# A change to a kernel

A Trainium2 kernel in raw Bass. Each change is traced through the code before it is run; then its result is given, and at the end why.

## The inputs

From the reference program:

~~~python
kernel_name = 'mk_adj_preln_d2_adj_r2_c9d73a'
~~~

The reference program's inputs, by name, type and shape:

~~~text
x: float32 [8, 1024, 384]
adj: float32 [8, 1024, 1024]
L0_gnn_Wq: float32 [384, 384]
L0_gnn_bq: float32 [384]
L0_gnn_Wk: float32 [384, 384]
L0_gnn_bk: float32 [384]
L0_gnn_Wv: float32 [384, 384]
L0_gnn_bv: float32 [384]
L0_gnn_beta: float32 []
L1_gnn_Wq: float32 [384, 384]
L1_gnn_Wk: float32 [384, 384]
L1_gnn_Wv: float32 [384, 384]
L1_gnn_bv: float32 [384]
L1_gnn_Wo: float32 [384, 384]
L1_gnn_bo: float32 [384]
~~~

## The kernel

This version passes the check below.

~~~python
from contextlib import ExitStack
import concourse.bass as bass
from concourse import mybir
F32 = mybir.dt.float32
F32R = mybir.dt.float32r
ALU = mybir.AluOpType
ACT = mybir.ActivationFunctionType
P = 128
B, N, D, H = 8, 1024, 384, 12
HD = D // H
NT = N // P
KD = D // P
HG = P // HD
HALF = 512
GROUPS = B * KD
CHUNK = 256
CHUNKS = N // CHUNK
QT = CHUNK // P
TILES = CHUNKS * HG * QT
CT = HG * QT
TRAIL = 4
LATE = 2
SLOTS = GROUPS * CHUNKS + LATE
EPS = 1e-5
MASKED = -9.0e15
BIG = 3.0e38
GONE = -1.0e30
TINY = 1.0e-30
class Scratch:
    def __init__(self, nc):
        self.q = nc.dram_tensor("q_parts", [GROUPS, 2, P, N], F32).ap()
        self.k = nc.dram_tensor("k_parts", [GROUPS, 2, P, N], F32).ap()
        self.v = nc.dram_tensor("v_rows", [GROUPS, P, NT * P], F32).ap()
        self.o = nc.dram_tensor("attended_t", [SLOTS, P, CHUNK], F32).ap()
        self.x1 = nc.dram_tensor("x_between", [B, N, D], F32).ap()
class Mem:
    def __init__(self, nc, ctx, tag):
        self.nc, self.ctx, self.tag = nc, ctx, tag
        self.holds = self.sem("holds")
    def hold(self, eng, sem, value):
        eng.wait_ge(sem, value)
        eng.sem_inc(self.holds, 1)
    def sb(self, name, shape, dt=F32):
        return self.ctx.enter_context(self.nc.sbuf_tensor(f"{name}_{self.tag}", shape, dt))
    def ps(self, name, shape):
        return self.ctx.enter_context(self.nc.psum_tensor(f"{name}_{self.tag}", shape, F32))
    def sem(self, name):
        return self.ctx.enter_context(self.nc.semaphore(f"{name}_{self.tag}"))
def project(nc, layer, x_in, ident_in, wq_in, wk_in, wv_in, bq_in, bk_in, bv_in, scratch):
    q_scale = float(HD) ** -0.5 if layer == 0 else float(D) ** -0.5
    UNITS = 2 * KD * 2
    with ExitStack() as ctx:
        m = Mem(nc, ctx, f"project{layer}")
        ident = m.sb("ident", [P, P])
        w = m.sb("w", [P, 3, KD, D])
        qk_bias = m.sb("qk_bias", [P, 2, KD])
        v_bias = m.sb("v_bias", [P, D])
        x = m.sb("x", [P, NT, D])
        att = m.sb("att", [P, KD * CHUNKS, CHUNK])
        h = m.sb("h", [P, NT, D])
        stats = m.sb("stats", [P, NT, 6])
        moments = m.sb("moments", [P, NT, 2])
        var = m.sb("var", [P, NT])
        std = m.sb("std", [P, NT])
        rstd = m.sb("rstd", [P, NT])
        h_t = m.sb("h_t", [P, KD, N])
        full = m.sb("full", [P, 2, HALF])
        high = m.sb("high", [P, 2, HALF], F32R)
        low = m.sb("low", [P, 2, HALF], F32R)
        v_out = m.sb("v_out", [P, 2, D])
        turn_ps = m.ps("turn_ps", [P, 2, HALF])
        att_ps = m.ps("att_ps", [P, 2, HALF])
        qk_ps = m.ps("qk_ps", [P, 2, HALF])
        v_ps = m.ps("v_ps", [P, 2, HALF])
        consts_in = m.sem("consts_in")
        x_loaded = m.sem("x_loaded")
        att_loaded = m.sem("att_loaded")
        x_free = m.sem("x_free")
        att_turned = m.sem("att_turned")
        x_added = m.sem("x_added")
        x1_stored = m.sem("x1_stored")
        stats_done = m.sem("stats_done")
        moments_done = m.sem("moments_done")
        var_ready = m.sem("var_ready")
        std_ready = m.sem("std_ready")
        rstd_ready = m.sem("rstd_ready")
        h_ready = m.sem("h_ready")
        h_turned = m.sem("h_turned")
        h_t_ready = m.sem("h_t_ready")
        qk_done = m.sem("qk_done")
        full_ready = m.sem("full_ready")
        high_ready = m.sem("high_ready")
        low_ready = m.sem("low_ready")
        qk_stored = [m.sem(f"qk_stored{i}") for i in range(2)]
        v_done = m.sem("v_done")
        v_ready = m.sem("v_ready")
        v_stored = [m.sem(f"v_stored{i}") for i in range(2)]
        N_CONSTS = 4 + (3 if layer == 0 else 1)
        block = ctx.enter_context(nc.Block())
        @block.sync
        def _(sp):
            for t, src in enumerate((wq_in, wk_in, wv_in)):
                sp.dma_start(w[:, t], src.rearrange("(c p) n -> p c n", p=P)).then_inc(consts_in, 16)
            sp.dma_start(ident[:], ident_in).then_inc(consts_in, 16)
            sp.dma_start(v_bias[:], bv_in.partition_broadcast(P)).then_inc(consts_in, 16)
            if layer == 0:
                sp.dma_start(qk_bias[:, 0, :], bq_in).then_inc(consts_in, 16)
                sp.dma_start(qk_bias[:, 1, :], bk_in).then_inc(consts_in, 16)
            with sp.Fori(0, B) as b:
                if layer == 1:
                    m.hold(sp, x_added, (b + 1) * NT)
                    sp.dma_start(scratch.x1[bass.ds(b, 1)].rearrange("a (t p) d -> p (a t) d", p=P), x[:]).then_inc(x1_stored, 16)
                for u in range(UNITS):
                    tensor, fg, half = u // (2 * KD), u // 2 % KD, u % 2
                    dst = (scratch.q, scratch.k)[tensor]
                    for part, tile, ready in ((0, high, high_ready), (1, low, low_ready)):
                        m.hold(sp, ready, b * UNITS + u + 1)
                        sp.dma_start(dst[bass.ds(b * KD + fg, 1), part, :, half * HALF:(half + 1) * HALF].rearrange("a p n -> (a p) n"),
                                     tile[:, u % 2].bitcast(F32)).then_inc(qk_stored[u % 2], 16)
                for t in range(NT):
                    m.hold(sp, v_ready, b * NT + t + 1)
                    sp.dma_start(scratch.v[bass.ds(b * KD, KD), :, t * P:(t + 1) * P].rearrange("g p f -> p g f"),
                                 v_out[:, t % 2].rearrange("p (g f) -> p g f", g=KD)).then_inc(v_stored[t % 2], 16)
            for i in range(2):
                sp.wait_ge(qk_stored[i], 32 * (UNITS // 2 * B + 1))
                sp.wait_ge(v_stored[i], 16 * (NT // 2 * B + 1))
            if layer == 1:
                sp.wait_ge(x1_stored, 16 * (B + 1))
        @block.gpsimd
        def _(pool):
            pool.nop().then_inc(x_free, NT)
            for i in range(2):
                pool.nop().then_inc(qk_stored[i], 32)
                pool.nop().then_inc(v_stored[i], 16)
            if layer == 1:
                pool.nop().then_inc(x1_stored, 16)
            with pool.Fori(0, B) as b:
                pool.wait_ge(x_free, NT * (b + 1))
                if layer == 1:
                    pool.wait_ge(x1_stored, 16 * (b + 1))
                pool.dma_start(x[:], x_in[bass.ds(b, 1)].rearrange("a (t p) d -> p (a t) d", p=P)).then_inc(x_loaded, 16)
                if layer == 1:
                    pool.dma_start(att[:], scratch.o[bass.ds(b * (KD * CHUNKS) + LATE, KD * CHUNKS)].rearrange("s p n -> p s n")).then_inc(att_loaded, 16)
        @block.scalar
        def _(act):
            with act.Fori(0, B) as b:
                act.wait_ge(var_ready, b + 1)
                nc.scalar.activation(std[:], var[:], ACT.Sqrt).then_inc(std_ready, 1)
                for t in range(NT):
                    act.wait_ge(h_turned, b * NT + t + 1)
                    nc.scalar.activation(h_t[:, :, t * P:(t + 1) * P], turn_ps[:, t % 2, 0:D].rearrange("p (c n) -> p c n", c=KD),
                                         ACT.Relu).then_inc(h_t_ready, 1)
                for u in range(UNITS):
                    act.wait_ge(full_ready, b * UNITS + u + 1)
                    act.wait_ge(qk_stored[u % 2], 32 * (b * (UNITS // 2) + u // 2 + 1))
                    nc.scalar.activation(high[:, u % 2], full[:, u % 2], ACT.Copy).then_inc(high_ready, 1)
        @block.vector
        def _(dve):
            dve.wait_ge(consts_in, 16 * N_CONSTS)
            with dve.Fori(0, B) as b:
                dve.wait_ge(x_loaded, 16 * (b + 1))
                if layer == 1:
                    for t in range(NT):
                        dve.wait_ge(att_turned, b * NT + t + 1)
                        nc.vector.tensor_tensor(x[:, t], x[:, t], att_ps[:, t % 2, 0:D], ALU.add).then_inc(x_added, 1)
                for t in range(NT):
                    if layer == 1:
                        dve.wait_ge(x_added, b * NT + t + 1)
                    nc.vector.bn_stats(stats[:, t], x[:, t]).then_inc(stats_done, 1)
                for t in range(NT):
                    m.hold(dve, stats_done, b * NT + t + 1)
                    nc.vector.bn_aggr(moments[:, t], stats[:, t]).then_inc(moments_done, 1)
                dve.wait_ge(moments_done, (b + 1) * NT)
                nc.vector.tensor_scalar(var[:], moments[:, :, 1], EPS, None, ALU.add).then_inc(var_ready, 1)
                dve.wait_ge(std_ready, b + 1)
                nc.vector.reciprocal(rstd[:], std[:]).then_inc(rstd_ready, 1)
                dve.wait_ge(rstd_ready, b + 1)
                for t in range(NT):
                    nc.vector.tensor_scalar(h[:, t], x[:, t], moments[:, t, 0:1], rstd[:, t:t + 1], ALU.subtract, ALU.mult).then_inc(h_ready, 1)
                dve.wait_ge(h_ready, (b + 1) * NT)
                dve.nop().then_inc(x_free, NT)
                for u in range(UNITS):
                    tensor, fg = u // (2 * KD), u // 2 % KD
                    dve.wait_ge(qk_done, b * UNITS + u + 1)
                    dve.wait_ge(qk_stored[u % 2], 32 * (b * (UNITS // 2) + u // 2 + 1))
                    bias = qk_bias[:, tensor, fg:fg + 1] if layer == 0 else 0.0
                    nc.vector.tensor_scalar(full[:, u % 2], qk_ps[:, u % 2], bias, 1.0 if tensor else q_scale,
                                            ALU.add, ALU.mult).then_inc(full_ready, 1)
                    dve.wait_ge(high_ready, b * UNITS + u + 1)
                    nc.vector.tensor_tensor(low[:, u % 2], full[:, u % 2], high[:, u % 2].bitcast(F32), ALU.subtract).then_inc(low_ready, 1)
                for t in range(NT):
                    dve.wait_ge(v_done, b * NT + t + 1)
                    dve.wait_ge(v_stored[t % 2], 16 * (b * (NT // 2) + t // 2 + 1))
                    nc.vector.tensor_tensor(v_out[:, t % 2], v_ps[:, t % 2, 0:D], v_bias[:], ALU.add).then_inc(v_ready, 1)
        @block.tensor
        def _(pe):
            pe.wait_ge(consts_in, 16 * N_CONSTS)
            with pe.Fori(0, B) as b:
                if layer == 1:
                    pe.wait_ge(att_loaded, 16 * (b + 1))
                    for t in range(NT):
                        if t >= 2:
                            pe.wait_ge(x_added, b * NT + t - 1)
                        for g in range(KD):
                            last = nc.tensor.transpose(att_ps[:, t % 2, g * P:(g + 1) * P],
                                                       att[:, g * CHUNKS + t // QT, (t % QT) * P:(t % QT + 1) * P], ident[:])
                        last.then_inc(att_turned, 1)
                for t in range(NT):
                    pe.wait_ge(h_ready, b * NT + t + 1)
                    if t >= 2:
                        pe.wait_ge(h_t_ready, b * NT + t - 1)
                    for c in range(KD):
                        last = nc.tensor.transpose(turn_ps[:, t % 2, c * P:(c + 1) * P], h[:, t, c * P:(c + 1) * P], ident[:])
                    last.then_inc(h_turned, 1)
                pe.wait_ge(h_t_ready, (b + 1) * NT)
                for u in range(UNITS):
                    tensor, fg, half = u // (2 * KD), u // 2 % KD, u % 2
                    if u >= 2:
                        pe.wait_ge(full_ready, b * UNITS + u - 1)
                    for c in range(KD):
                        last = nc.tensor.matmul(qk_ps[:, u % 2], w[:, tensor, c, fg * P:(fg + 1) * P],
                                                h_t[:, c, half * HALF:(half + 1) * HALF], start=(c == 0), stop=(c == KD - 1))
                    last.then_inc(qk_done, 1)
                for t in range(NT):
                    if t >= 2:
                        pe.wait_ge(v_ready, b * NT + t - 1)
                    for c in range(KD):
                        last = nc.tensor.matmul(v_ps[:, t % 2, 0:D], h_t[:, c, t * P:(t + 1) * P], w[:, 2, c, :],
                                                start=(c == 0), stop=(c == KD - 1))
                    last.then_inc(v_done, 1)
def attend(nc, layer, adj_in, ident_in, beta_in, scratch):
    with ExitStack() as ctx:
        m = Mem(nc, ctx, f"attend{layer}")
        ident = m.sb("ident", [P, P])
        ones = m.sb("ones", [P, HD])
        beta = m.sb("beta", [P, 1])
        q_st = m.sb("q_st", [P, HG, N], F32R)
        k_st = m.sb("k_st", [P, HG, N], F32R)
        v_now = m.sb("v_now", [P, NT, P])
        v_kept = m.sb("v_kept", [P, NT, P])
        bias = m.sb("bias", [P, NT, N])
        rows = m.sb("rows", [P, 4, N])
        neg_max = m.sb("neg_max", [P, TILES])
        if layer == 0:
            adj = m.sb("adj", [P, QT, N])
            masked = m.sb("masked", [P, N])
            shift = neg_max
        else:
            spare = m.sb("spare", [P, N])
            neg_min = m.sb("neg_min", [P, TILES])
            max_zero = m.sb("max_zero", [P, TILES])
            all_zero = m.sb("all_zero", [P, TILES])
            shift = m.sb("shift", [P, TILES])
        probs = m.sb("probs", [P, 2, HG, NT, CHUNK])
        pairs = m.sb("pairs", [P, 2, HG, NT // 2, CHUNK])
        sums_inv = m.sb("sums_inv", [P, 2, CHUNK])
        out_t = m.sb("out_t", [P, 2, CHUNK])
        s_ps = m.ps("s_ps", [P, 2, N])
        t_ps = m.ps("t_ps", [P, 2, HALF])
        o_ps = m.ps("o_ps", [P, 2, HALF])
        consts_in = m.sem("consts_in")
        inited = m.sem("inited")
        qk_loaded = [m.sem(f"qk_loaded{j}") for j in range(HG)]
        adj_loaded = [m.sem(f"adj_loaded{c}") for c in range(CHUNKS)]
        v_loaded = m.sem("v_loaded")
        v_copied = m.sem("v_copied")
        scored = m.sem("scored")
        negated = m.sem("negated")
        checked = m.sem("checked")
        max_zero_ready = m.sem("max_zero_ready")
        all_zero_ready = m.sem("all_zero_ready")
        shift_ready = m.sem("shift_ready") if layer else negated
        score_read = checked if layer else negated
        shifted_ready = m.sem("shifted_ready")
        turned = m.sem("turned")
        exp_done = m.sem("exp_done")
        paired = m.sem("paired")
        pv_done = m.sem("pv_done")
        masked_ready = m.sem("masked_ready")
        weighted = m.sem("weighted")
        bias_ready = m.sem("bias_ready")
        adj_used = m.sem("adj_used")
        sums_ready = m.sem("sums_ready")
        inv_ready = m.sem("inv_ready")
        out_ready = m.sem("out_ready")
        out_stored = [m.sem(f"out_stored{i}") for i in range(2)]
        QK_IN = 16 * 8
        block = ctx.enter_context(nc.Block())
        @block.sync
        def _(sp):
            def load_qk(r, j):
                heads = slice(j * HD, (j + 1) * HD)
                for row, part in enumerate((0, 0, 1, 1)):
                    sp.dma_start(q_st[row * HD:(row + 1) * HD, j].bitcast(F32),
                                 scratch.q[bass.ds(r, 1), part, heads, :].rearrange("a p n -> (a p) n")).then_inc(qk_loaded[j], 16)
                for row, part in enumerate((0, 1, 0, 1)):
                    sp.dma_start(k_st[row * HD:(row + 1) * HD, j].bitcast(F32),
                                 scratch.k[bass.ds(r, 1), part, heads, :].rearrange("a p n -> (a p) n")).then_inc(qk_loaded[j], 16)
            def load_adj(b, c):
                dst = adj[:] if layer == 0 else bias[:, c * QT:(c + 1) * QT]
                sp.dma_start(dst, adj_in[bass.ds(b, 1), c * CHUNK:(c + 1) * CHUNK, :].rearrange("a (t p) n -> p (a t) n", p=P)).then_inc(adj_loaded[c], 16)
            def load_v(r):
                sp.dma_start(v_now[:], scratch.v[bass.ds(r, 1)].rearrange("a p (t f) -> (a p) t f", t=NT)).then_inc(v_loaded, 16)
            def store(n, i):
                m.hold(sp, out_ready, n + 2)
                sp.dma_start(scratch.o[bass.ds(n, 1)].rearrange("a p n -> (a p) n"), out_t[:, i]).then_inc(out_stored[i], 16)
            def group(r, next_r, refill):
                for c in range(CHUNKS):
                    if c == CHUNKS - 1:
                        for j in range(HG // 2):
                            m.hold(sp, scored, r * TILES + c * CT + (j + 1) * QT)
                            load_qk(next_r, j)
                    store(r * CHUNKS + c, c % 2)
                    if c == CHUNKS - 1:
                        for j in range(HG // 2, HG):
                            m.hold(sp, scored, r * TILES + c * CT + (j + 1) * QT)
                            load_qk(next_r, j)
                    if refill is not None:
                        this_b, next_b = refill
                        if layer == 0:
                            m.hold(sp, adj_used, (this_b + 1) * CHUNKS + c)
                        else:
                            m.hold(sp, score_read, r * TILES + (c + 1) * CT + layer)
                        load_adj(next_b, c)
                m.hold(sp, pv_done, r * CHUNKS + CHUNKS - 2 + LATE + 1)
                m.hold(sp, v_copied, r + 2)
                load_v(next_r)
            sp.dma_start(ident[:], ident_in).then_inc(consts_in, 16)
            sp.dma_start(beta[:], beta_in.partition_broadcast(P)).then_inc(consts_in, 16)
            for c in range(CHUNKS):
                if c == 1:
                    for j in range(HG):
                        load_qk(0, j)
                    load_v(0)
                if layer == 0 and c:
                    m.hold(sp, adj_used, c)
                load_adj(0, c)
            with sp.Fori(0, B - 1) as b:
                with sp.Fori(0, KD - 1) as g:
                    group(b * KD + g, b * KD + g + 1, None)
                group(b * KD + KD - 1, b * KD + KD, (b, b + 1))
            for r in range(GROUPS - KD, GROUPS):
                group(r, min(r + 1, GROUPS - 1), (B - 1, B - 1) if r == GROUPS - 1 else None)
            for i in range(LATE):
                store(GROUPS * CHUNKS + i, i)
            for i in range(2):
                sp.wait_ge(out_stored[i], 16 * (SLOTS // 2 + 1))
            for j in range(HG):
                sp.wait_ge(qk_loaded[j], QK_IN * (GROUPS + 1))
            for c in range(CHUNKS):
                sp.wait_ge(adj_loaded[c], 16 * (B + 1))
            sp.wait_ge(v_loaded, 16 * (GROUPS + 1))
        @block.gpsimd
        def _(pool):
            nc.gpsimd.memset(probs[:, 0, :, 0], 1.0).then_inc(inited, 1)
            nc.gpsimd.memset(v_kept[:], 0.0).then_inc(inited, 1)
            nc.gpsimd.memset(ones[:], 1.0).then_inc(inited, 1)
            nc.gpsimd.memset(probs[:, 1], 1.0).then_inc(inited, 1)
            nc.gpsimd.memset(pairs[:], 2.0).then_inc(inited, 1)
            with pool.Fori(0, GROUPS) as r:
                for t in range(TILES):
                    m.hold(pool, shift_ready, r * TILES + t + 1)
                    nc.gpsimd.tensor_scalar(rows[:, t % 4], rows[:, t % 4], -1.0, shift[:, t:t + 1],
                                            ALU.mult, ALU.add).then_inc(shifted_ready, 1)
        @block.scalar
        def _(act):
            act.nop().then_inc(exp_done, 2 * TRAIL)
            for i in range(2):
                act.nop().then_inc(out_stored[i], 16)
            with act.Fori(0, GROUPS) as r:
                for t in range(TILES):
                    c, j, u = t // CT, t // QT % HG, t % QT
                    if t % CT == 0:
                        act.wait_ge(pv_done, r * CHUNKS + c - 2 + LATE + 1)
                    for half in range(2):
                        keys = slice(half * NT // 2, (half + 1) * NT // 2)
                        act.wait_ge(turned, (r * TILES + t) * 2 + half + 1)
                        nc.scalar.activation(probs[:, c % 2, j, keys, u * P:(u + 1) * P],
                                             t_ps[:, half].rearrange("p (k n) -> p k n", k=NT // 2), ACT.Exp).then_inc(exp_done, 1)
        @block.vector
        def _(dve):
            def make_bias(b, c):
                dve.wait_ge(adj_loaded[c], 16 * (b + 1))
                for u in range(QT):
                    n = (b * CHUNKS + c) * QT + u
                    dve.wait_ge(bias_ready, n + 1)
                    nc.vector.tensor_scalar(masked[:], adj[:, u], 0.0, MASKED, ALU.is_le, ALU.mult).then_inc(masked_ready, 1)
                    dve.wait_ge(masked_ready, n + 1)
                    nc.vector.tensor_scalar(adj[:, u], adj[:, u], 0.0, beta[:, 0:1], ALU.max, ALU.mult).then_inc(weighted, 1)
                    dve.wait_ge(weighted, n + 1)
                    nc.vector.tensor_tensor(bias[:, c * QT + u], adj[:, u], masked[:], ALU.add).then_inc(bias_ready, 1)
                dve.wait_ge(bias_ready, (b * CHUNKS + c + 1) * QT + 1)
                dve.nop().then_inc(adj_used, 1)
            def finish(n, n_half, i):
                dve.wait_ge(pv_done, n + 1)
                nc.vector.reciprocal(sums_inv[:, i], o_ps[:, i, CHUNK:]).then_inc(inv_ready, 1)
                dve.wait_ge(inv_ready, n + 1)
                dve.wait_ge(out_stored[i], 16 * (n_half + 1))
                nc.vector.tensor_tensor(out_t[:, i], o_ps[:, i, 0:CHUNK], sums_inv[:, i], ALU.mult).then_inc(out_ready, 1)
            def group(b, r, refill_b):
                for t in range(TILES):
                    c, qi = t // CT, t // CT * QT + t % QT
                    n = r * TILES + t
                    if layer == 1 and t % CT == 0:
                        dve.wait_ge(adj_loaded[c], 16 * (b + 1))
                    m.hold(dve, scored, n + 1)
                    nc.vector.tensor_tensor_reduce(out=rows[:, t % 4], in0=s_ps[:, t % 2], in1=bias[:, qi], scale=-1.0, scalar=BIG,
                                                   op0=ALU.add, op1=ALU.min, accum_out=neg_max[:, t:t + 1]).then_inc(negated, 1)
                    if layer == 1:
                        dve.wait_ge(negated, n + 1)
                        m.hold(dve, checked, n + 1)
                        nc.vector.tensor_tensor_reduce(out=spare[:], in0=s_ps[:, t % 2], in1=bias[:, qi], scale=-1.0, scalar=-BIG,
                                                       op0=ALU.add, op1=ALU.max, accum_out=neg_min[:, t:t + 1]).then_inc(checked, 1)
                        nc.vector.tensor_scalar(max_zero[:, t:t + 1], neg_max[:, t:t + 1], 0.0, GONE, ALU.is_equal, ALU.mult).then_inc(max_zero_ready, 1)
                        dve.wait_ge(checked, n + 2)
                        dve.wait_ge(max_zero_ready, n + 1)
                        nc.vector.scalar_tensor_tensor(all_zero[:, t:t + 1], neg_min[:, t:t + 1], 0.0, max_zero[:, t:t + 1],
                                                       ALU.is_equal, ALU.mult).then_inc(all_zero_ready, 1)
                        dve.wait_ge(all_zero_ready, n + 1)
                        nc.vector.tensor_tensor(shift[:, t:t + 1], all_zero[:, t:t + 1], neg_max[:, t:t + 1], ALU.add).then_inc(shift_ready, 1)
                    if t % QT == 1:
                        before = (t - TRAIL) % TILES
                        buf, j = before // CT % 2, before // QT % HG
                        dve.wait_ge(exp_done, 2 * (n + 1))
                        nc.vector.tensor_tensor(pairs[:, buf, j], probs[:, buf, j, 0:NT // 2], probs[:, buf, j, NT // 2:], ALU.add).then_inc(paired, 1)
                    if t % CT == 3:
                        finish(r * CHUNKS + c, r * (CHUNKS // 2) + c // 2, c % 2)
                    if t == 2 * CT:
                        dve.wait_ge(v_loaded, 16 * (r + 1))
                        dve.wait_ge(pv_done, r * CHUNKS - 1 + LATE + 1)
                        nc.vector.tensor_copy(v_kept[:], v_now[:]).then_inc(v_copied, 1)
                    if refill_b is not None and layer == 0 and t % CT == CT - 1:
                        dve.wait_ge(negated, n + 1)
                        make_bias(refill_b, c)
            dve.nop().then_inc(bias_ready, 1)
            dve.nop().then_inc(out_ready, 1)
            dve.nop().then_inc(v_copied, 1)
            dve.nop().then_inc(checked, 1)
            dve.wait_ge(consts_in, 32)
            dve.wait_ge(inited, 5)
            if layer == 0:
                for c in range(CHUNKS):
                    make_bias(0, c)
            with dve.Fori(0, B) as b:
                with dve.Fori(0, KD - 1) as g:
                    group(b, b * KD + g, None)
                group(b, b * KD + KD - 1, b + 1)
            for j in range(HG - TRAIL // QT, HG):
                dve.wait_ge(exp_done, 2 * (GROUPS * TILES + TRAIL))
                nc.vector.tensor_tensor(pairs[:, 1, j], probs[:, 1, j, 0:NT // 2], probs[:, 1, j, NT // 2:], ALU.add).then_inc(paired, 1)
            for i in range(LATE):
                n = GROUPS * CHUNKS + i
                finish(n, n // 2, i)
        @block.tensor
        def _(pe):
            def score(t, n):
                c, j, u = t // CT, t // QT % HG, t % QT
                queries = slice((c * QT + u) * P, (c * QT + u + 1) * P)
                for half in range(2):
                    last = nc.tensor.matmul(s_ps[:, t % 2, half * HALF:(half + 1) * HALF], q_st[:, j, queries],
                                            k_st[:, j, half * HALF:(half + 1) * HALF], start=True, stop=True)
                last.then_inc(scored, 1)
            def values(i, v, kt):
                for j in range(HG):
                    last = nc.tensor.matmul(o_ps[j * HD:(j + 1) * HD, i, 0:CHUNK], v[:, kt, j * HD:(j + 1) * HD],
                                            probs[:, i, j, kt], start=(kt == 0), stop=(kt == NT - 1), skip_group_check=True)
                return last
            def sums(i, kp):
                for j in range(HG):
                    last = nc.tensor.matmul(o_ps[j * HD:(j + 1) * HD, i, CHUNK:], ones[:], pairs[:, i, j, kp],
                                            start=False, stop=(kp == NT // 2 - 1), skip_group_check=True)
                return last
            pe.wait_ge(inited, 5)
            pe.wait_ge(consts_in, 32)
            values(0, v_kept, 0)
            sums(0, 0).then_inc(pv_done, 1)
            for t in range(2):
                pe.wait_ge(qk_loaded[t // QT], QK_IN)
                score(t, t)
            with pe.Fori(0, GROUPS) as r:
                for t in range(TILES):
                    c = t // CT
                    n = r * TILES + t
                    ahead = t + 2
                    if ahead % TILES < CT and ahead % QT == 0:
                        pe.wait_ge(qk_loaded[ahead % TILES // QT], QK_IN * (r + 1 + ahead // TILES))
                    pe.wait_ge(score_read, n + 1 + layer)
                    score(ahead % TILES, n + 2)
                    pe.wait_ge(shifted_ready, n + 1)
                    for half in range(2):
                        pe.wait_ge(exp_done, (n + TRAIL - 1) * 2 + half + 1)
                        for k in range(NT // 2):
                            kt = half * NT // 2 + k
                            last = nc.tensor.transpose(t_ps[:, half, k * P:(k + 1) * P], rows[:, t % 4, kt * P:(kt + 1) * P], ident[:])
                        last.then_inc(turned, 1)
                    if t % CT == 0:
                        pe.wait_ge(exp_done, 2 * (n + TRAIL))
                        pe.wait_ge(out_ready, r * CHUNKS + c + 1)
                        if c == 0:
                            pe.wait_ge(v_copied, r + 1)
                        if c == 1:
                            pe.wait_ge(v_loaded, 16 * (r + 1))
                    kt = t % CT
                    values((c + 1) % 2, v_now if c else v_kept, kt)
                    if kt >= NT // 2:
                        if kt == NT // 2:
                            pe.wait_ge(paired, (r * CHUNKS + c) * HG + HG // 2)
                        last = sums((c + 1) % 2, kt - NT // 2)
                    if kt == NT - 1:
                        last.then_inc(pv_done, 1)
            pe.wait_ge(exp_done, 2 * (GROUPS * TILES + TRAIL))
            pe.wait_ge(out_ready, GROUPS * CHUNKS + 1)
            pe.wait_ge(v_copied, GROUPS + 1)
            for kt in range(NT):
                values(1, v_kept, kt)
            pe.wait_ge(paired, GROUPS * CHUNKS * HG + HG // 2)
            for kp in range(NT // 2):
                last = sums(1, kp)
            last.then_inc(pv_done, 1)
def finish(nc, wo_in, bo_in, scratch, out):
    with ExitStack() as ctx:
        m = Mem(nc, ctx, "finish")
        w = m.sb("w", [P, KD, D])
        bo = m.sb("bo", [P, D])
        x = m.sb("x", [P, 2, NT, D])
        att = m.sb("att", [P, 2, KD * CHUNKS, CHUNK])
        y_ps = m.ps("y_ps", [P, 2, HALF])
        consts_in = m.sem("consts_in")
        loaded = [m.sem(f"loaded{i}") for i in range(2)]
        biased = m.sem("biased")
        multiplied = m.sem("multiplied")
        added = m.sem("added")
        stored = [m.sem(f"stored{i}") for i in range(2)]
        block = ctx.enter_context(nc.Block())
        @block.sync
        def _(sp):
            sp.dma_start(w[:], wo_in.rearrange("(c p) n -> p c n", p=P)).then_inc(consts_in, 16)
            sp.dma_start(bo[:], bo_in.partition_broadcast(P)).then_inc(consts_in, 16)
            def load(b, i):
                sp.dma_start(x[:, i], scratch.x1[bass.ds(b, 1)].rearrange("a (t p) d -> p (a t) d", p=P)).then_inc(loaded[i], 16)
                sp.dma_start(att[:, i], scratch.o[bass.ds(b * (KD * CHUNKS) + LATE, KD * CHUNKS)].rearrange("s p n -> p s n")).then_inc(loaded[i], 16)
            for i in range(2):
                load(i, i)
            for b in range(B):
                i = b % 2
                sp.wait_ge(added, (b + 1) * NT)
                sp.dma_start(out[b].rearrange("(t p) d -> p t d", p=P), x[:, i]).then_inc(stored[i], 16)
                if b + 2 < B:
                    sp.wait_ge(stored[i], 16 * (b // 2 + 1))
                    load(b + 2, i)
            for i in range(2):
                sp.wait_ge(stored[i], 16 * (B // 2))
        @block.vector
        def _(dve):
            dve.wait_ge(consts_in, 32)
            with dve.Fori(0, B, 2) as b0:
                for i in range(2):
                    dve.wait_ge(loaded[i], 32 * (b0 // 2 + 1))
                    for t in range(NT):
                        n = (b0 + i) * NT + t
                        nc.vector.tensor_tensor(x[:, i, t], x[:, i, t], bo[:], ALU.add).then_inc(biased, 1)
                        dve.wait_ge(multiplied, n + 1)
                        dve.wait_ge(biased, n + 1)
                        nc.vector.tensor_tensor(x[:, i, t], x[:, i, t], y_ps[:, t % 2, 0:D], ALU.add).then_inc(added, 1)
        @block.tensor
        def _(pe):
            pe.wait_ge(consts_in, 32)
            dummy = None
            for b in range(B):
                i = b % 2
                pe.wait_ge(loaded[i], 32 * (b // 2 + 1))
                for t in range(NT):
                    n = b * NT + t
                    if n >= 2:
                        pe.wait_ge(added, n - 1)
                    for g in range(KD):
                        last = nc.tensor.matmul(y_ps[:, t % 2, 0:D], att[:, i, g * CHUNKS + t // QT, (t % QT) * P:(t % QT + 1) * P],
                                                w[:, g, :], start=(g == 0), stop=(g == KD - 1))
                    last.then_inc(multiplied, 1)
def build(nc, x, adj, wq0, bq0, wk0, bk0, wv0, bv0, beta, wq1, wk1, wv1, bv1, wo1, bo1, ident, out):
    scratch = Scratch(nc)
    project(nc, 0, x, ident, wq0, wk0, wv0, bq0, bk0, bv0, scratch)
    attend(nc, 0, adj, ident, beta, scratch)
    project(nc, 1, x, ident, wq1, wk1, wv1, None, None, bv1, scratch)
    attend(nc, 1, adj, ident, beta, scratch)
    finish(nc, wo1, bo1, scratch, out)
def kernel(**inputs):
    import numpy as np
    import concourse.bacc as bacc
    from concourse.bass_utils import run_bass_kernel_spmd
    a = {k: np.asarray(v) for k, v in inputs.items()}
    arrays = {
        "x": a["x"], "adj": a["adj"],
        "wq0": a["L0_gnn_Wq"], "bq0": a["L0_gnn_bq"].reshape(KD, P).T, "wk0": a["L0_gnn_Wk"], "bk0": a["L0_gnn_bk"].reshape(KD, P).T,
        "wv0": a["L0_gnn_Wv"], "bv0": a["L0_gnn_bv"], "beta": a["L0_gnn_beta"].reshape(1),
        "wq1": a["L1_gnn_Wq"].T, "wk1": a["L1_gnn_Wk"].T, "wv1": a["L1_gnn_Wv"].T, "bv1": a["L1_gnn_bv"],
        "wo1": a["L1_gnn_Wo"].T, "bo1": a["L1_gnn_bo"],
        "ident": np.eye(P, dtype=np.float32),
    }
    arrays = {f"in_{k}": np.ascontiguousarray(v) for k, v in arrays.items()}
    nc = bacc.Bacc("TRN2", target_bir_lowering=False, num_devices=1)
    args = [nc.dram_tensor(k, v.shape, mybir.dt.from_np(v.dtype), kind="ExternalInput").ap() for k, v in arrays.items()]
    args.append(nc.dram_tensor("out_y", (B, N, D), F32, kind="ExternalOutput").ap())
    build(nc, *args)
    r = run_bass_kernel_spmd(nc, [arrays], core_ids=[0])
    return r.results[0]["out_y"]
~~~

## The check

Each version is built for the chip and then run in the instruction-level simulator with its race detector on. The run must end, and the outputs must be finite and agree with the reference within bounds. A version can fail by a data race, a semaphore race, a deadlock, NaN or inf, wrong values, a read of memory that it has not written, or a refusal by the build. The simulator fills memory that was never written with NaN and refuses most reads of bytes that still belong to an earlier tile.

## Change 1, to the kernel above

~~~diff
--- before.py
+++ after.py
@@ -18,6 +18,9 @@
 QT = CHUNK // P
 TILES = CHUNKS * HG * QT
 CT = HG * QT
+BIAS_STEPS = ((), (0,), (1,), (2,), (3, 4), (5,), (), ())
+INVERT_AT = 2
+DIVIDE_AT = 5
 TRAIL = 4
 LATE = 2
 SLOTS = GROUPS * CHUNKS + LATE
@@ -243,7 +246,7 @@
         neg_max = m.sb("neg_max", [P, TILES])
         if layer == 0:
             adj = m.sb("adj", [P, QT, N])
-            masked = m.sb("masked", [P, N])
+            masked = m.sb("masked", [P, QT, N])
             shift = neg_max
         else:
             spare = m.sb("spare", [P, N])
@@ -253,7 +256,7 @@
             shift = m.sb("shift", [P, TILES])
         probs = m.sb("probs", [P, 2, HG, NT, CHUNK])
         pairs = m.sb("pairs", [P, 2, HG, NT // 2, CHUNK])
-        sums_inv = m.sb("sums_inv", [P, 2, CHUNK])
+        undivided = m.sb("undivided", [P, 2, HALF])
         out_t = m.sb("out_t", [P, 2, CHUNK])
         s_ps = m.ps("s_ps", [P, 2, N])
         t_ps = m.ps("t_ps", [P, 2, HALF])
@@ -276,12 +279,12 @@
         exp_done = m.sem("exp_done")
         paired = m.sem("paired")
         pv_done = m.sem("pv_done")
+        positive_ready = m.sem("positive_ready")
+        sign_ready = m.sem("sign_ready")
         masked_ready = m.sem("masked_ready")
-        weighted = m.sem("weighted")
         bias_ready = m.sem("bias_ready")
-        adj_used = m.sem("adj_used")
-        sums_ready = m.sem("sums_ready")
         inv_ready = m.sem("inv_ready")
+        taken = m.sem("taken")
         out_ready = m.sem("out_ready")
         out_stored = [m.sem(f"out_stored{i}") for i in range(2)]
         QK_IN = 16 * 8
@@ -302,9 +305,12 @@
             def load_v(r):
                 sp.dma_start(v_now[:], scratch.v[bass.ds(r, 1)].rearrange("a p (t f) -> (a p) t f", t=NT)).then_inc(v_loaded, 16)
             def store(n, i):
-                m.hold(sp, out_ready, n + 2)
+                m.hold(sp, out_ready, n + LATE + 1)
                 sp.dma_start(scratch.o[bass.ds(n, 1)].rearrange("a p n -> (a p) n"), out_t[:, i]).then_inc(out_stored[i], 16)
             def group(r, next_r, refill):
+                if refill is not None and layer == 0:
+                    m.hold(sp, bias_ready, (refill[0] + 1) * CHUNKS * QT)
+                    load_adj(refill[1], 0)
                 for c in range(CHUNKS):
                     if c == CHUNKS - 1:
                         for j in range(HG // 2):
@@ -317,11 +323,12 @@
                             load_qk(next_r, j)
                     if refill is not None:
                         this_b, next_b = refill
-                        if layer == 0:
-                            m.hold(sp, adj_used, (this_b + 1) * CHUNKS + c)
-                        else:
+                        if layer == 1:
                             m.hold(sp, score_read, r * TILES + (c + 1) * CT + layer)
-                        load_adj(next_b, c)
+                            load_adj(next_b, c)
+                        elif c < CHUNKS - 1:
+                            m.hold(sp, bias_ready, ((this_b + 1) * CHUNKS + c + 1) * QT)
+                            load_adj(next_b, c + 1)
                 m.hold(sp, pv_done, r * CHUNKS + CHUNKS - 2 + LATE + 1)
                 m.hold(sp, v_copied, r + 2)
                 load_v(next_r)
@@ -333,7 +340,7 @@
                         load_qk(0, j)
                     load_v(0)
                 if layer == 0 and c:
-                    m.hold(sp, adj_used, c)
+                    sp.wait_ge(bias_ready, c * QT)
                 load_adj(0, c)
             with sp.Fori(0, B - 1) as b:
                 with sp.Fori(0, KD - 1) as g:
@@ -352,6 +359,10 @@
             sp.wait_ge(v_loaded, 16 * (GROUPS + 1))
         @block.gpsimd
         def _(pool):
+            def divide(n, n_half, i):
+                pool.wait_ge(inv_ready, n * 2 + 2)
+                pool.wait_ge(out_stored[i], 16 * (n_half + 1))
+                nc.gpsimd.tensor_tensor(out_t[:, i], undivided[:, i, 0:CHUNK], undivided[:, i, CHUNK:], ALU.mult).then_inc(out_ready, 1)
             nc.gpsimd.memset(probs[:, 0, :, 0], 1.0).then_inc(inited, 1)
             nc.gpsimd.memset(v_kept[:], 0.0).then_inc(inited, 1)
             nc.gpsimd.memset(ones[:], 1.0).then_inc(inited, 1)
@@ -362,12 +373,31 @@
                     m.hold(pool, shift_ready, r * TILES + t + 1)
                     nc.gpsimd.tensor_scalar(rows[:, t % 4], rows[:, t % 4], -1.0, shift[:, t:t + 1],
                                             ALU.mult, ALU.add).then_inc(shifted_ready, 1)
+                    if t % CT == DIVIDE_AT:
+                        c = t // CT
+                        divide(r * CHUNKS + c, r * (CHUNKS // 2) + c // 2, c % 2)
+            for i in range(LATE):
+                n = GROUPS * CHUNKS + i
+                divide(n, n // 2, i)
         @block.scalar
         def _(act):
-            act.nop().then_inc(exp_done, 2 * TRAIL)
-            for i in range(2):
-                act.nop().then_inc(out_stored[i], 16)
-            with act.Fori(0, GROUPS) as r:
+            def bias_part(b, c, step):
+                u, op = step // 3, step % 3
+                n = (b * CHUNKS + c) * QT + u
+                if op == 0:
+                    act.wait_ge(adj_loaded[c], 16 * (b + 1))
+                    nc.scalar.activation(adj[:, u], adj[:, u], ACT.Relu).then_inc(positive_ready, 1)
+                elif op == 1:
+                    act.wait_ge(positive_ready, n + 1)
+                    nc.scalar.activation(masked[:, u], adj[:, u], ACT.Sign).then_inc(sign_ready, 1)
+                else:
+                    act.wait_ge(sign_ready, n + 1)
+                    nc.scalar.activation(masked[:, u], masked[:, u], ACT.Copy, bias=MASKED, scale=-MASKED).then_inc(masked_ready, 1)
+            def take(n, i):
+                act.wait_ge(pv_done, n + 1)
+                act.wait_ge(out_ready, n + LATE - 1)
+                nc.scalar.activation(undivided[:, i], o_ps[:, i], ACT.Copy).then_inc(taken, 1)
+            def group(r, refill_b):
                 for t in range(TILES):
                     c, j, u = t // CT, t // QT % HG, t % QT
                     if t % CT == 0:
@@ -377,26 +407,38 @@
                         act.wait_ge(turned, (r * TILES + t) * 2 + half + 1)
                         nc.scalar.activation(probs[:, c % 2, j, keys, u * P:(u + 1) * P],
                                              t_ps[:, half].rearrange("p (k n) -> p k n", k=NT // 2), ACT.Exp).then_inc(exp_done, 1)
+                    if t % CT == 0:
+                        take(r * CHUNKS + c, c % 2)
+                    elif refill_b is not None and layer == 0:
+                        for step in BIAS_STEPS[t % CT]:
+                            bias_part(refill_b, c, step)
+            act.nop().then_inc(exp_done, 2 * TRAIL)
+            act.nop().then_inc(taken, 1)
+            for i in range(2):
+                act.nop().then_inc(out_stored[i], 16)
+            act.wait_ge(consts_in, 32)
+            if layer == 0:
+                for c in range(CHUNKS):
+                    if c:
+                        act.wait_ge(bias_ready, c * QT)
+                    for step in range(3 * QT):
+                        bias_part(0, c, step)
+            with act.Fori(0, B) as b:
+                with act.Fori(0, KD - 1) as g:
+                    group(b * KD + g, None)
+                group(b * KD + KD - 1, b + 1)
+            for i in range(LATE):
+                take(GROUPS * CHUNKS + i, i)
         @block.vector
         def _(dve):
-            def make_bias(b, c):
-                dve.wait_ge(adj_loaded[c], 16 * (b + 1))
-                for u in range(QT):
-                    n = (b * CHUNKS + c) * QT + u
-                    dve.wait_ge(bias_ready, n + 1)
-                    nc.vector.tensor_scalar(masked[:], adj[:, u], 0.0, MASKED, ALU.is_le, ALU.mult).then_inc(masked_ready, 1)
-                    dve.wait_ge(masked_ready, n + 1)
-                    nc.vector.tensor_scalar(adj[:, u], adj[:, u], 0.0, beta[:, 0:1], ALU.max, ALU.mult).then_inc(weighted, 1)
-                    dve.wait_ge(weighted, n + 1)
-                    nc.vector.tensor_tensor(bias[:, c * QT + u], adj[:, u], masked[:], ALU.add).then_inc(bias_ready, 1)
-                dve.wait_ge(bias_ready, (b * CHUNKS + c + 1) * QT + 1)
-                dve.nop().then_inc(adj_used, 1)
-            def finish(n, n_half, i):
-                dve.wait_ge(pv_done, n + 1)
-                nc.vector.reciprocal(sums_inv[:, i], o_ps[:, i, CHUNK:]).then_inc(inv_ready, 1)
-                dve.wait_ge(inv_ready, n + 1)
-                dve.wait_ge(out_stored[i], 16 * (n_half + 1))
-                nc.vector.tensor_tensor(out_t[:, i], o_ps[:, i, 0:CHUNK], sums_inv[:, i], ALU.mult).then_inc(out_ready, 1)
+            def make_bias(b, c, u):
+                m.hold(dve, masked_ready, (b * CHUNKS + c) * QT + u + 1)
+                nc.vector.scalar_tensor_tensor(bias[:, c * QT + u], adj[:, u], beta[:, 0:1], masked[:, u],
+                                               ALU.mult, ALU.add).then_inc(bias_ready, 1)
+            def invert(n, i, half):
+                dve.wait_ge(taken, n + 2)
+                part = undivided[:, i, CHUNK + half * P:CHUNK + (half + 1) * P]
+                nc.vector.reciprocal(part, part).then_inc(inv_ready, 1)
             def group(b, r, refill_b):
                 for t in range(TILES):
                     c, qi = t // CT, t // CT * QT + t % QT
@@ -423,24 +465,25 @@
                         buf, j = before // CT % 2, before // QT % HG
                         dve.wait_ge(exp_done, 2 * (n + 1))
                         nc.vector.tensor_tensor(pairs[:, buf, j], probs[:, buf, j, 0:NT // 2], probs[:, buf, j, NT // 2:], ALU.add).then_inc(paired, 1)
-                    if t % CT == 3:
-                        finish(r * CHUNKS + c, r * (CHUNKS // 2) + c // 2, c % 2)
+                    if t % CT in (INVERT_AT, 2 * INVERT_AT):
+                        invert(r * CHUNKS + c, c % 2, t % CT // INVERT_AT - 1)
                     if t == 2 * CT:
                         dve.wait_ge(v_loaded, 16 * (r + 1))
                         dve.wait_ge(pv_done, r * CHUNKS - 1 + LATE + 1)
                         nc.vector.tensor_copy(v_kept[:], v_now[:]).then_inc(v_copied, 1)
-                    if refill_b is not None and layer == 0 and t % CT == CT - 1:
+                    if refill_b is not None and layer == 0 and t // QT % HG == HG - 1:
                         dve.wait_ge(negated, n + 1)
-                        make_bias(refill_b, c)
-            dve.nop().then_inc(bias_ready, 1)
-            dve.nop().then_inc(out_ready, 1)
+                        make_bias(refill_b, c, t % QT)
+            dve.nop().then_inc(out_ready, LATE)
             dve.nop().then_inc(v_copied, 1)
             dve.nop().then_inc(checked, 1)
             dve.wait_ge(consts_in, 32)
             dve.wait_ge(inited, 5)
             if layer == 0:
                 for c in range(CHUNKS):
-                    make_bias(0, c)
+                    for u in range(QT):
+                        make_bias(0, c, u)
+                dve.wait_ge(bias_ready, CHUNKS * QT)
             with dve.Fori(0, B) as b:
                 with dve.Fori(0, KD - 1) as g:
                     group(b, b * KD + g, None)
@@ -449,8 +492,8 @@
                 dve.wait_ge(exp_done, 2 * (GROUPS * TILES + TRAIL))
                 nc.vector.tensor_tensor(pairs[:, 1, j], probs[:, 1, j, 0:NT // 2], probs[:, 1, j, NT // 2:], ALU.add).then_inc(paired, 1)
             for i in range(LATE):
-                n = GROUPS * CHUNKS + i
-                finish(n, n // 2, i)
+                for half in range(2):
+                    invert(GROUPS * CHUNKS + i, i, half)
         @block.tensor
         def _(pe):
             def score(t, n):
@@ -495,7 +538,7 @@
                         last.then_inc(turned, 1)
                     if t % CT == 0:
                         pe.wait_ge(exp_done, 2 * (n + TRAIL))
-                        pe.wait_ge(out_ready, r * CHUNKS + c + 1)
+                        pe.wait_ge(taken, r * CHUNKS + c + 1)
                         if c == 0:
                             pe.wait_ge(v_copied, r + 1)
                         if c == 1:
@@ -509,7 +552,7 @@
                     if kt == NT - 1:
                         last.then_inc(pv_done, 1)
             pe.wait_ge(exp_done, 2 * (GROUPS * TILES + TRAIL))
-            pe.wait_ge(out_ready, GROUPS * CHUNKS + 1)
+            pe.wait_ge(taken, GROUPS * CHUNKS + 1)
             pe.wait_ge(v_copied, GROUPS + 1)
             for kt in range(NT):
                 values(1, v_kept, kt)
~~~

### Trace

1. The hunks, in order.
- Constants: `BIAS_STEPS`, `INVERT_AT = 2`, `DIVIDE_AT = 5`.
- SBUF: `masked` gains a QT axis; `sums_inv` [P,2,256] becomes `undivided` [P,2,512].
- Semaphores: `positive_ready`, `sign_ready` and `taken` come in; `weighted`, `adj_used` and `sums_ready` go.
- SP: `store` waits `n + LATE + 1`. The layer 0 adj refill is keyed to `bias_ready`, with chunk 0 loaded at the group start.
- Pool: `divide` writes `out_t`.
- ACT: `bias_part` and `take`, with the group loop nested over b and g.
- DVE: `make_bias` is one instruction; `invert` works in place in two halves; the nops change.
- PE: waits on `taken` replace waits on `out_ready`.

2. Space in layer 0, bytes per partition. ident 512, ones 128, beta 4, q_st and k_st 32768, v_now and v_kept 8192, bias 32768, rows 16384, neg_max 128, adj 8192, masked 8192, probs 65536, pairs 32768, undivided 4096, out_t 2048. The total is 211716. The Trainium skill's SBUF page gives about 208 KiB usable. The margin is about 1,100 bytes, so small alignment padding fits. Layer 1 has `spare` (4096) and no adj or masked, so it is smaller. PSUM is unchanged at 4+2+2 banks.

3. Operands. `take` is a ScalarE PSUM read into SBUF. `divide` on Pool touches only SBUF `undivided` and `out_t`, so the no-PSUM rule holds. `ACT.Copy` has immediate bias and scale. For adj ≤ 0, Relu gives 0, Sign gives 0, and Copy gives MASKED. For adj > 0, 9e15·1 − 9e15 is exactly 0, since both constants round alike. `scalar_tensor_tensor` then forms relu(adj)·beta + masked, the old value.

4. `taken` against PE. The nop gives 1. With m = 4r+c, PE chunk m writes bank (m+1)%2, which last held item m−1. Its wait is `taken >= m+1`, meaning the nop plus takes 0..m−1. m=0 needs 1, from the nop. m=5 needs 6, take(4) done, and bank 0 is free. The final PE section waits 97, take(95) done, bank 1. `take(n)` waits `pv_done >= n+1` and reads bank n%2 while PE fills the other. Both the value columns and the sum columns of the item are finished by then, since `pv_done` sits on the last `sums`. No bank overlap.

5. `undivided`. Can `take(n)` overwrite bytes still read? It waits `out_ready >= n+1`. The DVE nop gives 2, and divides 0..n−2 give n−1 more, so divide(n−2), the last reader of that slot, is complete. n=0 and n=1 pass on the nop alone, correctly. `invert` waits `taken >= n+2`, the nop plus take 0..n. At t%CT = 2 and 4 the half is 0 and 1, columns 256:384 and 384:512. `divide` waits `inv_ready >= 2n+2`, both halves. Through `taken` this also covers the ACT-written value half.

6. `out_t` and `out_stored`. `divide` waits 16·(n_half+1): the nop's 16 plus n_half stores. For n=97, n_half is 48, and slots 1,3,..,95 are 48 stores. `store(n)` waits n+3, the two from the nop plus divides 0..n. n=97 waits 100, and the total is 2+98 = 100. Two stores on one semaphore never overlap, because divide(n+2) waited for store(n). The DVE nop precedes any Pool increment of `out_ready`, because divide(0) needs `inv_ready`. The ACT nops on `out_stored` precede store(0) through divide(0). No wait is met by a wrong increment.

7. Adj refill. `bias_ready` now starts at 0. Startup: SP waits 2, 4, 6 before chunks 1, 2, 3, and ACT waits the same before its steps. Refill with b=0: SP waits 8 and loads chunk 0. After chunk 0's two biases it waits 10 and loads chunk 1, then 12, then 14. DVE increments to 10, 12, 14 and 16 at t=7, 15, 23 and 31. Last group: (7+1)·8 = 64 is met, and ACT waits `adj_loaded[c] >= 144`, supplied by 9 loads. The end wait 16·(B+1) agrees.

8. `masked` and adj reuse. ACT waits `adj_loaded[c]`, whose load followed `bias_ready` for the previous chunk, so earlier DVE reads of `masked` and `adj` are finished. Sign waits `positive_ready` and the in-place Copy waits `sign_ready`. With n = (b·4+c)·2+u, the step order 0..5 gives exactly these counts. DVE waits `masked_ready`.

9. Bias overwrite. `make_bias` u=0 runs at t%CT=6 and u=1 at 7, each right after the last reader of that row, with `wait_ge(negated, n+1)` between. Is the new bias visible to the next group, now that the trailing wait is gone? Startup has an explicit wait of 8. Chunks 0..2 close through SP's `bias_ready` wait, `adj_loaded`, ACT, then `masked_ready` back to DVE.

10. Chunk 3 has no such loop: bias rows 6 and 7 are written at t=30 and 31 and read next at t=24 and 25 of the following group. In between DVE waits on `scored`, which PE raised after waiting `negated` from later DVE instructions. The Trainium skill's PSUM page says VectorE queues are strict FIFO and that attached increments fire on completion. A later `negated` therefore follows the bias write. This closes, though on FIFO completion rather than on a `bias_ready` wait.

11. Deadlock in a refill chunk. DVE t=2 waits `take`, which follows ACT's exps for t=0; these need PE's t=0 transposes, which need `negated` for t=0 only. DVE t=6 needs ACT through t=3. DVE t=7 needs ACT t=5, whose turn needs PE t=5: score(7) needs `negated` of t=5, and Pool must shift t=5. Pool's divide follows that shift and needs DVE's t=4 invert, already issued. `paired` at PE t=4 needs DVE t=3. No cycle.

12. SP order. The store of chunk 3 waits Pool t=29, DVE t=28, independent of qk_loaded[2] and [3]. SP's end-of-group hold needs PE t=31, which needs no next-group adj; ACT t=1 of the refill group merely waits. Pool's divide of the next group's chunk 1 needs store c=3, issued before `load_v`. Its chunk 2 needs store c=0, issued after it. No cycle.

13. Layer 1 skips bias parts, keeps its `checked` protocol, and uses take/invert/divide with the same counts. Items 0 and 1 have nonzero sums from ones times initialized pairs, so reciprocals stay finite.

14. No fault was found. The riskiest access is the next-group read of bias chunk 3, closed by `pe.wait_ge(score_read, n + 1 + layer)` and DVE's `scored` hold. The margin of about 1,100 bytes comes second. The forecast is a pass.

Verdict before the run: it passes the check (chance of passing: 83 in 100).

### Result

The version passed the check.

## Why change 1 passed

A near version deadlocked:

~~~text
DeadlockException: Deadlock detected!
simulate(): machine quiescent with 14 timeline(s) still parked — deadlock:
  Core 0: PE waits for ACT, ACT waits for SP, SP waits for PE.
  The program has branches, so an instruction said to be still to come may never run.
  Core 0: PE is stuck at I-4167 (Matmult, kernel.py:531): exp_done_attend0 (Sem146) is 188 and must be >= 189. ACT I-1775 (Activation, kernel.py:403) adds 1 on each pass of its loop, and ACT is stuck in that loop at I-2584; 127 more instructions would add to it.
[cut]
~~~

From that version to this one:

~~~diff
--- before.py
+++ after.py
@@ -19,4 +19,5 @@
 TILES = CHUNKS * HG * QT
 CT = HG * QT
+BIAS_STEPS = ((), (0,), (1,), (2,), (3, 4), (5,), (), ())
 INVERT_AT = 2
 DIVIDE_AT = 5
@@ -308,4 +309,7 @@
                 sp.dma_start(scratch.o[bass.ds(n, 1)].rearrange("a p n -> (a p) n"), out_t[:, i]).then_inc(out_stored[i], 16)
             def group(r, next_r, refill):
+                if refill is not None and layer == 0:
+                    m.hold(sp, bias_ready, (refill[0] + 1) * CHUNKS * QT)
+                    load_adj(refill[1], 0)
                 for c in range(CHUNKS):
                     if c == CHUNKS - 1:
@@ -320,9 +324,10 @@
                     if refill is not None:
                         this_b, next_b = refill
-                        if layer == 0:
-                            m.hold(sp, bias_ready, ((this_b + 1) * CHUNKS + c) * QT)
-                        else:
+                        if layer == 1:
                             m.hold(sp, score_read, r * TILES + (c + 1) * CT + layer)
-                        load_adj(next_b, c)
+                            load_adj(next_b, c)
+                        elif c < CHUNKS - 1:
+                            m.hold(sp, bias_ready, ((this_b + 1) * CHUNKS + c + 1) * QT)
+                            load_adj(next_b, c + 1)
                 m.hold(sp, pv_done, r * CHUNKS + CHUNKS - 2 + LATE + 1)
                 m.hold(sp, v_copied, r + 2)
@@ -405,6 +410,7 @@
                     if t % CT == 0:
                         take(r * CHUNKS + c, c % 2)
-                    elif refill_b is not None and layer == 0 and t % CT <= 3 * QT:
-                        bias_part(refill_b, c, t % CT - 1)
+                    elif refill_b is not None and layer == 0:
+                        for step in BIAS_STEPS[t % CT]:
+                            bias_part(refill_b, c, step)
             act.nop().then_inc(exp_done, 2 * TRAIL)
             act.nop().then_inc(taken, 1)
~~~

The tightest place is the adjacency refill of chunk 3 in layer 0. ACT waits for it in `bias_part` after the exps of t=25.

In the near version, SP issued `load_adj(next_b, c)` at the end of the `c` iteration. For c=3 that came after the `load_qk` hold for j=3, which needs `scored` = r·32+24+8 = r·32+32.

The message fits r=2, the first refill group. The value 188 is 8 from the nop plus 90 tiles, so ACT has finished t=25. PE needs 189 = (91+3)·2+1, so n=91, t=27. PE has by then issued score(29), giving `scored` = 94. SP passes j=2 (94) but likely stands at j=3 (96), which needs PE at t=29. PE needs ACT's exp of t=26, and ACT needs adj chunk 3 from SP. That is the printed PE–ACT–SP cycle.

Now `load_adj(next_b, c + 1)` issues chunk 3 in iteration c=2. It sits behind the store of chunk 2 and `bias_ready` 14, which DVE reaches at t=23 from ACT's step 5 at t=21. Both lie before ACT's wait after t=25. Chunk 0 is loaded before the loop, when `bias_ready` 8 is already met.

The rule comes from the code and message: SP waits in program order, so a load must precede any hold that can be met only after its consumer has passed its wait for that load.

The trace in hindsight. The forecast was right. Step 7 recounted the shifted refill (8, 10, 12, 14), and steps 11 and 12 looked for cycles. They cleared `paired`, divide, store and `load_v`, but never set the chunk 3 load against the `scored` hold for j=3, the place where the near version died. Step 12 covers chunk 3's store and stops short of that hold. Recounted: 211716 bytes with about 1,100 left, `bias_ready` 64, `adj_loaded` 144 from nine loads, `out_ready` 100. The pass settles the space doubt of step 2 for this build, and the cycle doubts of steps 11 and 12. The FIFO argument of step 10 rests on the PSUM page; the pass adds nothing for the chip, where the kernel was not run.

To carry over. When a refill load moves within an in-order DMA queue, list every hold ahead of it in its iteration, including those for other buffers. Check that each can be met while the load's consumer is already waiting, above all in the last chunk, where extra holds appear.
